# A change to a kernel

A Trainium2 kernel in raw Bass. Each change is traced through the code before it is run; then its result is given, and at the end why.

## The inputs

The reference program's inputs, by name, type and shape:

~~~text
x: float32 [3125, 128]
src: int32 [53125]
dst: int32 [53125]
edge_attr_32: float32 [53125, 32]
L0_gnn_Wq: float32 [128, 128]
L0_gnn_bq: float32 [128]
L0_gnn_Wk: float32 [128, 128]
L0_gnn_bk: float32 [128]
L0_gnn_Wv: float32 [128, 128]
L0_gnn_bv: float32 [128]
L0_gnn_We: float32 [32, 8]
L0_gnn_be: float32 [8]
L0_gnn_Wo: float32 [128, 128]
L0_gnn_bo: float32 [128]
L1_gnn_W: float32 [128, 128]
L1_gnn_b: float32 [128]
~~~

## The kernel

This version passes the check below. Parts that the changes do not touch are left out, as marked.

~~~python
from contextlib import ExitStack
import numpy as np
import concourse.bass as bass
from concourse import mybir
F32 = mybir.dt.float32
BF16 = mybir.dt.bfloat16
I32 = mybir.dt.int32
ALU = mybir.AluOpType
ACT = mybir.ActivationFunctionType
AX_X = mybir.AxisListType.X
P = 128
N = 3125
NT = 25
NPAD = NT * P
E = 53125
T = 13
GE = P * T
GROUPS = -(-E // GE)
H = 8
DH = 16
D = 128
EF = 32
C = H * (DH + 1)
HT = H * T
BIG = -1.0e30
EPS_LN = 1e-5
ATANH_MAX = 1.0 - 1e-5
SERIES_BELOW = 0.125
HI, LO = 50, 64
PCH = 5
CH = [(0, 4), (4, 8), (8, 12), (12, 13)]
NCH = len(CH)
TA = CH[2][1]
class Steps:
    def __init__(self, nc, eng, sem, base):
        self.nc, self.eng, self.sem, self.base, self.k = nc, eng, sem, base, 0
    def mark(self, ins):
        self.k += 1
        ins.then_inc(self.sem, 1)
    def sync(self):
        self.eng.wait_ge(self.sem, self.base + self.k)
    def then(self, ins):
        self.mark(ins)
        self.eng.wait_ge(self.sem, self.base + self.k)
    def check(self, total):
        assert self.k == total, (self.k, total)
def wait_apart(eng, sem, value, passed):
    if not isinstance(value, int):
        value = eng.to_reg(value)
    eng.wait_ge(*passed)
    eng.wait_ge(sem, value)
NA = 11
NB = 5
N1 = 13
SC = H + C + 1
TILES = GROUPS * T
NE = 14
NN = 2
NE1 = 1
NN1 = 13
def rsqrt(link, y, v, t):
    nc_v = link.nc.vector
    link.then(nc_v.tensor_scalar(y.bitcast(I32), v.bitcast(I32), 1, None, ALU.logical_shift_right))
    link.then(nc_v.tensor_scalar(y.bitcast(I32), y.bitcast(I32), -1.0, float(0x5F3759DF), ALU.mult, ALU.add))
    for _ in range(3):
        link.then(nc_v.tensor_tensor(t, y, y, ALU.mult))
        link.then(nc_v.scalar_tensor_tensor(out=t, in0=t, scalar=-0.5, in1=v, op0=ALU.mult, op1=ALU.mult))
        link.then(nc_v.scalar_tensor_tensor(out=y, in0=t, scalar=1.5, in1=y, op0=ALU.add, op1=ALU.mult))
def build(nc, x, src_t, dst_t, dst_before, dst_after, dst_first, attr, wqkv, bqkv, we, be, wo, bo, w1t, b1,
          ident_in, iota_in, imj_in, out):
    q_tab = nc.dram_tensor("q_tab", (NPAD, D), F32, kind="Internal").ap()
    kv_tab = nc.dram_tensor("kv_tab", (NPAD, 2 * D), F32, kind="Internal").ap()
    x2_tab = nc.dram_tensor("x2_tab", (NPAD, D + 1), F32, kind="Internal").ap()
    hs_tab = nc.dram_tensor("hs_tab", (NPAD, D), F32, kind="Internal").ap()
    dinv_tab = nc.dram_tensor("dinv_tab", (NPAD, 1), F32, kind="Internal").ap()
    od_tab = nc.dram_tensor("od_tab", (NPAD, 1), F32, kind="Internal").ap()
    state_tab = nc.dram_tensor("state_tab", (NPAD, SC), F32, kind="Internal").ap()
    sum_tab = nc.dram_tensor("sum_tab", (NPAD, D), F32, kind="Internal").ap()
    line_tab = nc.dram_tensor("line_tab", (2 * GROUPS, P), F32, kind="Internal").ap()
    with ExitStack() as ctx:
        def sb(name, shape, dt=F32):
            return ctx.enter_context(nc.sbuf_tensor(name, shape, dt))
        def pb(name, shape, dt=F32):
            return ctx.enter_context(nc.psum_tensor(name, shape, dt))
        def sem(name):
            return ctx.enter_context(nc.semaphore(name))
# ... lines 87 to 142 left out
        S = sb("S", [P, 2, T, P])
        ST = sb("ST", [P, 2, T, P])
# ... lines 145 to 160 left out
        R = sb("R", [P, 2, C + 1])
# ... lines 162 to 185 left out
        faults = sb("faults", [P, 1])
        faults_row = sb("faults_row", [1, P])
        orderly_i = sb("orderly_i", [1, 1], I32)
        e_query = kv[:, 0, 0, 0:D]
        e_kv = kv[:, 0, 1, :]
        e_old = kv[:, 0, 2, 0:SC]
        e_new = kv[:, 0, 3, 0:SC]
        e_prod = kv[:, 0, 4, 0:D]
        same_dst, same_src, far_dst, dst_rep, src_rep = [ST[:, 0, i, :] for i in range(5)]
        sc_rep = S[:, 0, 0:H, :]
        sc_seen = S[:, 1, 0:H, :]
        e_wv = wv[:, 0, :]
        e_attr = attr_s[0:EF, 0, 3, :]
        e_idx = sb("e_idx", [P, 2], I32)
        e_ids = sb("e_ids", [P, 2])
        e_sc = sb("e_sc", [P, H])
        e_max = sb("e_max", [P, H])
        e_exp = sb("e_exp", [P, 2, H])
        e_od = sb("e_od", [P, 2])
        ps_q = [pb(f"ps_q{i}", [P, 512]) for i in range(2)]
        ps_s = [pb(f"ps_s{i}", [P, 512]) for i in range(2)]
        ps_b = pb("ps_b", [P, 512])
        ps_r = pb("ps_r", [P, 512])
        ps_c = pb("ps_c", [P, 512])
        ps_f = pb("ps_f", [P, 512])
        p_bias = ps_c[:, 384:384 + HT]
        p_v1 = ps_b[0:H, 128:256]
        p_c1 = ps_b[:, 256:256 + H]
        p_v2 = ps_b[0:H, 288:416]
        p_c2 = ps_b[:, 416:416 + H]
        p_rc = ps_c[:, 0:C + 1]
        p_fb = ps_c[:, 256:256 + H]
        s_in = sem("s_in")
        s_w = sem("s_w")
        s_xin = [sem(f"s_xin{i}") for i in range(NT // PCH)]
        s_od_st = sem("s_od_st")
        s_line_st = sem("s_line_st")
        s_line = sem("s_line")
        s_pool0 = sem("s_pool0")
        s_dv0 = sem("s_dv0")
        s_reset = sem("s_reset")
        s_reset8 = sem("s_reset8")
        s_base = sem("s_base")
        s_part = sem("s_part")
        s_partT = sem("s_partT")
        s_partrow = sem("s_partrow")
        s_ber = sem("s_ber")
        s_zero = sem("s_zero")
        s_xn = sem("s_xn")
        s_xnT = sem("s_xnT")
        s_hT = sem("s_hT")
        s_qkvp = sem("s_qkvp")
        s_qkv = sem("s_qkv")
        s_tab = [sem(f"s_tab{i}") for i in range(2)]
        s_oh = sem("s_oh")
        s_hist = sem("s_hist")
        s_od = sem("s_od")
        s_idx = sem("s_idx")
        s_attr = [sem(f"s_attr{i}") for i in range(2)]
        s_qwin = [sem(f"s_qwin{i}") for i in range(2)]
        s_xwin = [sem(f"s_xwin{i}") for i in range(2)]
        s_kv = [[sem(f"s_kv{i}_{c}") for c in range(NCH)] for i in range(2)]
        s_S = sem("s_S")
        s_Sa = sem("s_Sa")
        s_Sab = sem("s_Sab")
        s_nloc = sem("s_nloc")
        s_stp = sem("s_stp")
        s_st = sem("s_st")
        s_qt = sem("s_qt")
        s_prod = sem("s_prod")
        s_bias = sem("s_bias")
        s_sc = sem("s_sc")
        s_v1 = sem("s_v1")
        s_v1T = sem("s_v1T")
        s_cf = sem("s_cf")
        s_cfT = sem("s_cfT")
        s_v2 = sem("s_v2")
        s_v2T = sem("s_v2T")
        s_cb = sem("s_cb")
        s_cbT = sem("s_cbT")
        s_dfac = sem("s_dfac")
        s_fac = sem("s_fac")
        s_facd = sem("s_facd")
        s_z = sem("s_z")
        s_p = sem("s_p")
        s_wv = sem("s_wv")
        s_agg = sem("s_agg")
        s_rc = sem("s_rc")
        s_R = sem("s_R")
        s_agn = sem("s_agn")
        s_agTp = sem("s_agTp")
        s_agT = sem("s_agT")
        s_o = sem("s_o")
        s_x2 = sem("s_x2")
        s_x2st = sem("s_x2st")
        s_xn2 = sem("s_xn2")
        s_xn2T = sem("s_xn2T")
        s_h2T = sem("s_h2T")
        s_h1 = sem("s_h1")
        s_nc = sem("s_nc")
        s_ln = sem("s_ln")
        s_dinv = sem("s_dinv")
        s_b1d = sem("s_b1d")
        s_hs = sem("s_hs")
        s_hsst = sem("s_hsst")
        s_dA = sem("s_dA")
        s_dB = sem("s_dB")
        s_dM = sem("s_dM")
        s_pad = sem("s_pad")
        s_x2l = [sem(f"s_x2l{i}") for i in range(NT // PCH)]
        s_odl = sem("s_odl")
        s_dvst = sem("s_dvst")
        s_odw = sem("s_odw")
        s_faults = sem("s_faults")
        s_faultsT = sem("s_faultsT")
        s_orderly = sem("s_orderly")
        s_idx1 = sem("s_idx1")
        s_xw1 = [sem(f"s_xw1{i}") for i in range(2)]
        s_g1 = [sem(f"s_g1{i}") for i in range(2)]
        s_S1 = sem("s_S1")
        s_agg1 = sem("s_agg1")
        s_R1 = sem("s_R1")
        s_ss1 = sem("s_ss1")
        s_zz1 = sem("s_zz1")
        s_norm1 = sem("s_norm1")
        s_th1 = sem("s_th1")
        s_y1 = sem("s_y1")
        s_yst = sem("s_yst")
        s_d1 = sem("s_d1")
        (s_e_blank, s_e_init, s_e_idx, s_e_attr, s_e_rep, s_e_repT, s_e_bias, s_e_sc, s_e_scT, s_e_z, s_e_exp, s_e_wv,
         s_e_sum, s_e_new, s_e_own) = (s_stp, s_st, s_qt, s_prod, s_bias, s_sc, s_v1, s_v1T, s_cf, s_cfT, s_v2, s_v2T,
                                       s_cb, s_cbT, s_dA)
        s_e_got = s_kv[0]
        s_e_put = s_attr
        (s_n_got, s_n_agn, s_n_agTp, s_n_agT, s_n_o, s_n_x2, s_n_put, s_n_own) = (
            s_xwin[0], s_agn, s_agTp, s_agT, s_o, s_x2, s_x2st, s_dB)
        (s_e_blank1, s_e_init1, s_e_idx1, s_e_put1, s_e_rep1, s_e_repT1, s_e_same1, s_e_sum1, s_e_new1, s_e_own1) = (
            s_dfac, s_fac, s_facd, s_z, s_p, s_wv, s_agg, s_agg1, s_rc, s_R1)
        s_e_got1 = s_g1
        (s_n_got1, s_n_z1, s_n_ss1, s_n_norm1, s_n_th1, s_n_y1, s_n_put1, s_n_own1) = (
            s_xw1[0], s_zz1, s_ss1, s_norm1, s_th1, s_y1, s_yst, s_d1)
        block = ctx.enter_context(nc.Block())
        def node_rows(tab):
            return tab.rearrange("(p n) d -> p n d", n=NT)
        turned = [ps_f, ps_c]
        def h1_of(i):
            bank = [ps_q[0], ps_q[1], ps_s[0], ps_s[1], ps_b, ps_r, turned[1]][i // 4]
            return bank[:, i % 4 * D:(i % 4 + 1) * D]
        def known(g):
            return isinstance(g, int)
        def orderly(eng, passed):
            wait_apart(eng, s_orderly, 1, passed)
            return eng.to_reg(eng.value_load(orderly_i[0:1, 0:1], min_val=0, max_val=1))
        @block.sync
        def _(sp):
            for c in range(NT // PCH):
                rows = slice(PCH * c, PCH * c + PCH)
                sp.dma_start(xt[:, rows, 0:D], node_rows(x)[:, rows, :]).then_inc(s_xin[c], 16)
            for dst, src in ((wqkv_s[:], wqkv), (bqkv_s[:], bqkv.partition_broadcast(P)), (ident[:], ident_in)):
                sp.dma_start(dst, src).then_inc(s_w, 16)
            for dst, src in ((iota[:], iota_in), (imj[:], imj_in),
                             (dst_i[:].rearrange("p g t -> p (g t)"), dst_t),
                             (src_i[:].rearrange("p g t -> p (g t)"), src_t),
                             (before_i[:], dst_before), (after_i[:], dst_after),
                             (first_i[:], dst_first.partition_broadcast(P)), (be_s[:], be), (wo_s[:], wo),
                             (bo_s[:], bo), (w1_s[:], w1t), (b1_s[:], b1.partition_broadcast(P))):
                sp.dma_start(dst, src).then_inc(s_in, 16)
            sp.wait_ge(s_pool0, 1)
            for k in range(4):
                sp.dma_start(we4[EF * k:EF * k + EF, H * k:H * k + H], we).then_inc(s_in, 16)
            for c in range(NT // PCH):
                sp.wait_ge(s_qkv, PCH * (c + 1))
                rows = slice(PCH * c, PCH * c + PCH)
                sp.dma_start(node_rows(q_tab)[:, rows, :], qkv[:, c % 2, :, 0:D]).then_inc(s_tab[c % 2], 16)
                sp.dma_start(node_rows(kv_tab)[:, rows, :], qkv[:, c % 2, :, D:3 * D]).then_inc(s_tab[c % 2], 16)
            sp.wait_ge(s_partrow, 2)
            sp.dma_start(line_tab, part_rows[:]).then_inc(s_line_st, 16)
            sp.wait_ge(s_line_st, 16)
            sp.dma_start(line[:], line_tab.partition_broadcast(H)).then_inc(s_line, 16)
            sp.wait_ge(s_base, 1)
            sp.wait_ge(s_tab[0], 32 * 3)
            sp.wait_ge(s_tab[1], 32 * 2)
            def base_of(g):
                return sp.value_load(base_i[0:1, g:g + 1] if known(g) else base_i[0:1, bass.ds(g, 1)],
                                     min_val=0, max_val=N - P)
            def load_edges(g, b):
                if not (known(g) and g < 2):
                    wait_apart(sp, s_bias, g - 1, (s_base, 1))
                sp.dma_start(attr_s[:, b, 0:3, :],
                             attr[bass.ds(g, 1), 0:3 * P, :].rearrange("o (k p) e -> p (o k) e", p=P)).then_inc(s_attr[b], 16)
                sp.dma_start(attr_s[0:EF, b, 3, :],
                             attr[bass.ds(g, 1), 3 * P:T * EF, :].rearrange("o p e -> p (o e)")).then_inc(s_attr[b], 16)
                w = base_of(g)
                if not (known(g) and g < 2):
                    wait_apart(sp, s_qt, NCH * (g - 1), (s_base, 1))
                sp.dma_start(qwin[:, b, :], q_tab[bass.ds(w, P), :]).then_inc(s_qwin[b], 16)
            def load_nodes(g, b):
                w = base_of(g)
                if not (known(g) and g < 2):
                    wait_apart(sp, s_x2, 2 * g - 2, (s_base, 1))
                sp.dma_start(xwin[:, b, 0:D], x[bass.ds(w, P), :]).then_inc(s_xwin[b], 16)
            def store_nodes(g, b):
                w = base_of(g)
                wait_apart(sp, s_x2, 2 * g + 2, (s_base, 1))
                if not (known(g) and g == 0):
                    wait_apart(sp, s_x2st, 16 * g, (s_base, 1))
                sp.dma_start(x2_tab[bass.ds(w, P), :], x2[:, b, :]).then_inc(s_x2st, 16)
            in_order = orderly(sp, (s_base, 1))
            with sp.If_eq(in_order, 1):
                load_edges(0, 0)
                load_edges(1, 1)
                load_nodes(0, 0)
                load_nodes(1, 1)
                sp.wait_ge(s_zero, 1)
                sp.dma_start(x2_tab[N:NPAD, :], zero_rows[:]).then_inc(s_pad, 16)
                with sp.Fori(1, GROUPS // 2) as n:
                    for b in range(2):
                        load_edges(2 * n + b, b)
                        store_nodes(2 * n + b - 2, b)
                        load_nodes(2 * n + b, b)
                store_nodes(GROUPS - 2, 0)
                sp.wait_ge(s_od, GROUPS)
                sp.dma_start(od_tab.rearrange("(h l) o -> h (l o)", l=LO), od_s[:]).then_inc(s_od_st, 16)
                sp.wait_ge(s_od_st, 16)
                sp.dma_start(od_t[:], od_tab.rearrange("(p n) o -> p (n o)", n=NT)).then_inc(s_odl, 16)
                store_nodes(GROUPS - 1, 1)
                sp.wait_ge(s_x2st, 16 * GROUPS)
                sp.wait_ge(s_pad, 16)
            with sp.Else():
                sp.wait_ge(s_e_blank, 3)
                for i in range(NT):
                    sp.dma_start(state_tab[P * i:P * i + P, :], e_new).then_inc(s_e_init, 16)
                sp.dma_start(od_tab.rearrange("(p n) o -> p (n o)", n=NT), od_t[:]).then_inc(s_e_init, 16)
                with sp.Fori(0, TILES) as k:
                    wait_apart(sp, s_e_idx, 2 * k + 2, (s_base, 1))
                    sp.dma_start(e_attr, attr.rearrange("g (t e) p -> (g t) e p", e=EF)[bass.ds(k, 1)]
                                 .rearrange("o e p -> e (o p)")).then_inc(s_e_attr, 16)
                sp.wait_ge(s_e_put[0], 16 * TILES)
                sp.wait_ge(s_e_put[1], 16 * TILES)
                with sp.Fori(0, NT) as n:
                    sp.dma_start(e_old, state_tab[bass.ds(n * P, P), :]).then_inc(s_n_got, 16)
                    sp.dma_start(e_kv[:, 0:D], x[bass.ds(n * P, P), :]).then_inc(s_n_got, 16)
                    wait_apart(sp, s_n_x2, 2 * n + 2, (s_base, 1))
                    sp.dma_start(x2_tab[bass.ds(n * P, P), :], x2[:, 0, :]).then_inc(s_n_put, 16)
                    wait_apart(sp, s_n_put, 16 * n + 16, (s_base, 1))
                sp.dma_start(od_t[:], od_tab.rearrange("(p n) o -> p (n o)", n=NT)).then_inc(s_odl, 16)
            for c in range(NT // PCH):
                rows = slice(PCH * c, PCH * c + PCH)
                sp.dma_start(xt[:, rows, :], node_rows(x2_tab)[:, rows, :]).then_inc(s_x2l[c], 16)
            sp.wait_ge(s_dinv, 1)
            sp.dma_start(dinv_tab.rearrange("(p n) o -> p (n o)", n=NT), dinv_t[:]).then_inc(s_dvst, 16)
            for c in range(NT // PCH):
                rows = slice(PCH * c, PCH * c + PCH)
                sp.wait_ge(s_hs, PCH * (c + 1))
                sp.dma_start(node_rows(hs_tab)[:, rows, :], hs_t[:, rows, :]).then_inc(s_hsst, 16)
            sp.wait_ge(s_dvst, 16)
            def load_window(g, b):
                w = base_of(g)
                if not (known(g) and g < 2):
                    wait_apart(sp, s_y1, g - 1, (s_base, 1))
                sp.dma_start(xwin[:, b, 0:D], x2_tab[bass.ds(w, P), 0:D]).then_inc(s_xw1[b], 16)
                sp.dma_start(xwin[:, b, D:D + 1], dinv_tab[bass.ds(w, P), :]).then_inc(s_xw1[b], 16)
            def store_out(g, b):
                w = base_of(g)
                wait_apart(sp, s_y1, g + 1, (s_base, 1))
                if not (known(g) and g == 0):
                    wait_apart(sp, s_yst, 16 * g, (s_base, 1))
                sp.dma_start(out[bass.ds(w, P), :], y_out[:, b, :]).then_inc(s_yst, 16)
            with sp.If_eq(in_order, 1):
                load_window(0, 0)
                load_window(1, 1)
                with sp.Fori(1, GROUPS // 2) as n:
                    for b in range(2):
# ... lines 459 to 468 left out
                def node_tile(n, rows=P):
                    sp.dma_start(e_old[:, 0:D], sum_tab[bass.ds(n * P, P), :]).then_inc(s_n_got1, 16)
                    sp.dma_start(xwin[:, 0, 0:D], x2_tab[bass.ds(n * P, P), 0:D]).then_inc(s_n_got1, 16)
                    sp.dma_start(xwin[:, 0, D:D + 1], dinv_tab[bass.ds(n * P, P), :]).then_inc(s_n_got1, 16)
                    wait_apart(sp, s_n_y1, n + 1, (s_base, 1))
                    sp.dma_start(out[bass.ds(n * P, rows), :], y_out[0:rows, 0, :]).then_inc(s_n_put1, 16)
                    wait_apart(sp, s_n_put1, 16 * n + 16, (s_base, 1))
# ... lines 476 to 479 left out
        def _(pool):
            nc.gpsimd.memset(we4[:], 0.0).then_inc(s_pool0, 1)
            pool.wait_ge(s_tab[0], 32 * 3)
            pool.wait_ge(s_tab[1], 32 * 2)
            def at(j):
                return bass.IndirectOffsetOnAxis(ap=e_idx[:, j:j + 1], axis=0)
            def gather(g, b):
                wait_apart(pool, s_idx, g + 1, (s_tab[0], 32 * 3))
                if not (known(g) and g < 2):
                    wait_apart(pool, s_wv, g - 1, (s_tab[0], 32 * 3))
                for c, (t0, t1) in enumerate(CH):
                    for t in range(t0, t1):
                        pool.indirect_dma_start(out=kv[:, b, t, :], out_offset=None, in_=kv_tab,
                                                in_offset=bass.IndirectOffsetOnAxis(ap=idx[:, b, t:t + 1], axis=0))\
                            .then_inc(s_kv[b][c], 16)
            in_order = orderly(pool, (s_tab[0], 32 * 3))
            with pool.If_eq(in_order, 1):
                gather(0, 0)
                gather(1, 1)
                with pool.Fori(1, GROUPS // 2) as n:
                    gather(2 * n, 0)
                    gather(2 * n + 1, 1)
            with pool.Else():
                pool.wait_ge(s_e_init, 16 * (NT + 1))
                with pool.Fori(0, TILES) as k:
                    wait_apart(pool, s_e_idx, 2 * k + 2, (s_tab[0], 32 * 3))
                    for i, (rows, tab, j) in enumerate(((e_query, q_tab, 0), (e_kv, kv_tab, 1), (e_old, state_tab, 0),
                                                        (e_od[:, 0:1], od_tab, 1))):
                        pool.indirect_dma_start(out=rows, out_offset=None, in_=tab, in_offset=at(j)).then_inc(s_e_got[i], 16)
                    wait_apart(pool, s_e_new, k + 1, (s_tab[0], 32 * 3))
                    pool.indirect_dma_start(out=state_tab, out_offset=at(0), in_=e_new, in_offset=None).then_inc(s_e_put[0], 16)
                    pool.indirect_dma_start(out=od_tab, out_offset=at(1), in_=e_od[:, 1:2], in_offset=None)\
                        .then_inc(s_e_put[1], 16)
            pool.wait_ge(s_hsst, 16 * (NT // PCH))
            def gather1(g, b):
                wait_apart(pool, s_idx1, g + 1, (s_tab[0], 32 * 3))
                if not (known(g) and g < 2):
                    wait_apart(pool, s_agg1, g - 1, (s_tab[0], 32 * 3))
                for t in range(T):
                    pool.indirect_dma_start(out=kv[:, b, t, 0:D], out_offset=None, in_=hs_tab,
                                            in_offset=bass.IndirectOffsetOnAxis(ap=idx[:, b, t:t + 1], axis=0))\
                        .then_inc(s_g1[b], 16)
            with pool.If_eq(in_order, 1):
                gather1(0, 0)
                gather1(1, 1)
                with pool.Fori(1, GROUPS // 2) as n:
                    gather1(2 * n, 0)
                    gather1(2 * n + 1, 1)
            with pool.Else():
                pool.wait_ge(s_e_init1, 16 * NT)
                with pool.Fori(0, TILES) as k:
                    wait_apart(pool, s_e_idx1, 2 * k + 2, (s_tab[0], 32 * 3))
                    pool.indirect_dma_start(out=e_kv[:, 0:D], out_offset=None, in_=hs_tab, in_offset=at(1)).then_inc(s_e_got1[0], 16)
                    pool.indirect_dma_start(out=e_old[:, 0:D], out_offset=None, in_=sum_tab, in_offset=at(0))\
                        .then_inc(s_e_got1[1], 16)
                    wait_apart(pool, s_e_new1, k + 1, (s_tab[0], 32 * 3))
                    pool.indirect_dma_start(out=sum_tab, out_offset=at(0), in_=e_new[:, 0:D], in_offset=None)\
                        .then_inc(s_e_put1, 16)
        @block.vector
        def _(dve):
            V = nc.vector
            pre = Steps(nc, dve, s_dv0, 0)
            pre.mark(V.memset(ones_row[:], 1.0))
            V.memset(zero_rows[:], 0.0).then_inc(s_zero, 1)
            pre.mark(V.memset(c1[:], BIG))
            pre.mark(V.memset(c2[:], BIG))
            pre.mark(V.memset(R[:], 0.0))
            pre.mark(V.memset(wv[:], 1.0))
            def set_idx(g, b, ready):
                V.tensor_copy(idx[:, b, :], src_i[:, g, :] if known(g) else
                              src_i[:, bass.ds(g, 1), :].rearrange("p g t -> p (g t)")).then_inc(ready, 1)
            def stats(st, arrived):
                for c in range(NT // PCH):
                    dve.wait_ge(arrived[c], 16)
                    for i in range(PCH * c, PCH * c + PCH):
                        st.mark(V.bn_stats(st6[:, i, :], xt[:, i, 0:D]))
                    if c:
                        for i in range(PCH * (c - 1), PCH * c):
                            st.mark(V.bn_aggr(mv[:, i, :], st6[:, i, :]))
                    st.sync()
                for i in range(NT - PCH, NT):
                    st.mark(V.bn_aggr(mv[:, i, :], st6[:, i, :]))
                st.sync()
            stats(pre, s_xin)
            pre.then(V.tensor_scalar(ve[:], mv[:, :, 1], EPS_LN, None, ALU.add))
            rsqrt(pre, rs_a[:], ve[:], rs_t[:])
            dve.wait_ge(s_w, 16 * 3)
            pre.mark(V.tensor_scalar(wqkv_s[:, 0:D], wqkv_s[:, 0:D], DH ** -0.5, None, ALU.mult))
            pre.then(V.tensor_scalar(bqkv_s[:, 0:D], bqkv_s[:, 0:D], DH ** -0.5, None, ALU.mult))
            def norm_tile(i):
                if i >= 4:
                    dve.wait_ge(s_xnT, i - 3)
                V.tensor_scalar(xn[:, i % 4, :], xt[:, i, 0:D], mv[:, i, 0:1], rs_a[:, i:i + 1],
                                ALU.subtract, ALU.mult).then_inc(s_xn, 1)
            def qkv_tile(i):
                c = i // PCH
                dve.wait_ge(s_qkvp, i + 1)
                if i % PCH == 0 and c >= 2:
                    dve.wait_ge(s_tab[c % 2], 32 * (c // 2))
                V.tensor_tensor(qkv[:, c % 2, i % PCH, :], ps_q[i % 2][:, 0:3 * D], bqkv_s[:],
                                ALU.add).then_inc(s_qkv, 1)
            for i in range(3):
                norm_tile(i)
            dve.wait_ge(s_in, 16 * 16)
            set_idx(0, 0, s_idx)
            set_idx(1, 1, s_idx)
            for i in range(3):
                norm_tile(i + 3)
                qkv_tile(i)
            GT3 = [P, GROUPS, T]
            pre.then(V.tensor_copy(first_f[:], first_i[:]))
            pre.then(V.tensor_scalar(base_f[:], first_f[:], float(N - P), None, ALU.min))
            V.tensor_copy(base_i[:], base_f[:]).then_inc(s_base, 1)
            pre.mark(V.memset(delta[:, 0:1], 0.0))
            pre.mark(V.tensor_tensor(delta[:, 1:], base_f[:, 1:], base_f[:, :-1], ALU.subtract))
            pre.mark(V.tensor_tensor(dloc[:], dst_i[:], base_f[:].unsqueeze(2).to_broadcast(GT3), ALU.subtract))
            pre.sync()
            pre.then(V.tensor_scalar(fwd_mask[:], dst_i[:], float(N), None, ALU.is_lt))
            c0, c1_, c2_, c3 = 0, GROUPS * (T - 1), GROUPS * T, 2 * GROUPS * T
            pre.mark(V.tensor_tensor(checks[:, c0:c1_].rearrange("p (g t) -> p g t", g=GROUPS),
                                     dst_i[:, :, 1:], dst_i[:, :, :-1], ALU.is_lt))
            pre.mark(V.tensor_tensor(checks[:, c1_:c2_], dst_i[:, :, 0], before_i[:], ALU.is_lt))
            pre.mark(V.scalar_tensor_tensor(out=checks[:, c2_:c3].rearrange("p (g t) -> p g t", g=GROUPS), in0=dloc[:],
                                            scalar=float(P - 1), in1=fwd_mask[:], op0=ALU.is_gt, op1=ALU.mult))
            pre.mark(V.tensor_scalar(checks[:, c3:c3 + GROUPS], delta[:], float(P), None, ALU.is_gt))
            pre.mark(V.tensor_scalar(checks[:, c3 + GROUPS:c3 + GROUPS + 1], base_f[:, 0:1], 0.0, None, ALU.is_gt))
            pre.then(V.tensor_scalar(checks[:, c3 + GROUPS + 1:], base_f[:, GROUPS - 1:], float(N - P), None, ALU.is_lt))
            V.tensor_reduce(faults[:], checks, AX_X, ALU.add).then_inc(s_faults, 1)
            for i in range(3, NT):
                if i + 3 < NT:
                    norm_tile(i + 3)
                qkv_tile(i)
                if i == 8:
                    dve.wait_ge(s_faultsT, 1)
                    pre.then(V.tensor_reduce(faults_row[:, 0:1], ps_b[0:1, 0:P], AX_X, ALU.add))
                    V.tensor_scalar(orderly_i[:], faults_row[:, 0:1], 0.5, None, ALU.is_lt).then_inc(s_orderly, 1)
            pre.mark(V.tensor_tensor(ofirst[:], first_f[:], base_f[:], ALU.subtract))
            pre.mark(V.tensor_tensor(part_reset[:, 0, :], dst_i[:, :, T - 1], before_i[:], ALU.not_equal))
            pre.mark(V.tensor_tensor(part_reset[:, 1, :], dst_i[:, :, 0], after_i[:], ALU.not_equal))
            pre.mark(V.tensor_tensor(fwd_reset[:, :, 1:], dst_i[:, :, 1:], dst_i[:, :, :-1], ALU.not_equal))
            pre.mark(V.memset(fwd_reset[:, :, 0:1], 1.0))
            pre.mark(V.tensor_tensor(bwd_reset[:, :, :-1], dst_i[:, :, 1:], dst_i[:, :, :-1], ALU.not_equal))
            pre.mark(V.memset(bwd_reset[:, :, T - 1:T], 1.0))
            pre.mark(V.tensor_tensor(fwd_mask[:], dst_i[:], before_i[:].unsqueeze(2).to_broadcast(GT3), ALU.not_equal))
            pre.then(V.tensor_tensor(bwd_mask[:], dst_i[:], after_i[:].unsqueeze(2).to_broadcast(GT3), ALU.not_equal))
            V.tensor_scalar(nloc[:], dloc[:], -1.0, None, ALU.mult).then_inc(s_nloc, 1)
            V.tensor_scalar(part_reset[:], part_reset[:], BIG, None, ALU.mult).then_inc(s_part, 1)
            V.tensor_scalar(fwd_reset[:], fwd_reset[:], BIG, None, ALU.mult).then_inc(s_reset, 1)
            V.tensor_scalar(bwd_reset[:], bwd_reset[:], BIG, None, ALU.mult).then_inc(s_reset, 1)
            pre.mark(V.tensor_scalar(fwd_mask[:], fwd_mask[:], BIG, None, ALU.mult))
            pre.then(V.tensor_scalar(bwd_mask[:], bwd_mask[:], BIG, None, ALU.mult))
            def col(tile, g):
                return tile[:, g:g + 1] if known(g) else tile[:, bass.ds(g, 1)]
            def col3(tile, g):
                return (tile[:, g:g + 1, :] if known(g) else tile[:, bass.ds(g, 1), :]).rearrange("p g t -> p (g t)")
            def one_hots(g, b, used, ready, t0=0):
                if not (known(g) and g < 2):
                    dve.wait_ge(used, g - 1)
                V.tensor_scalar(shift[:, b, :], imj[:], col(delta, g), None, ALU.is_equal).then_inc(ready, 1)
                V.tensor_tensor(S[:, b, t0:T, :], col3(dloc, g)[:, t0:T].unsqueeze(2).to_broadcast([P, T - t0, P]),
                                iota[:].unsqueeze(1).to_broadcast([P, T - t0, P]), ALU.is_equal).then_inc(ready, 1)
            one_hots(0, 0, None, s_S, TA)
            dve.wait_ge(s_partT, 1)
            V.tensor_copy(part_rows[0:GROUPS, :], ps_b[0:GROUPS, 0:P]).then_inc(s_partrow, 1)
            V.tensor_copy(part_rows[GROUPS:, :], ps_b[GROUPS:2 * GROUPS, 0:P][:, ::-1]).then_inc(s_partrow, 1)
            pre.mark(V.tensor_copy(rep_hi[:], iota[:, 0:LO].unsqueeze(2).to_broadcast([P, LO, T])))
            pre.then(V.tensor_scalar(part_i, src_i[:], 6, None, ALU.logical_shift_right))
            pre.then(V.tensor_copy(hi_f[:], part_i))
            pre.then(V.tensor_scalar(part_i, src_i[:], LO - 1, None, ALU.bitwise_and))
            pre.then(V.tensor_copy(lo_f[:], part_i))
            pre.mark(V.memset(od_s[:], 0.0))
            dve.wait_ge(s_reset8, 2 * H)
            dve.wait_ge(s_line, 16)
            def source_one_hots(g, b):
                if not (known(g) and g < 2):
                    dve.wait_ge(s_hist, g - 1)
                for oh, part, m in ((oh_hi, hi_f, HI), (oh_lo, lo_f, LO)):
                    V.tensor_tensor(oh[:, b], col3(part, g).unsqueeze(1).to_broadcast([P, m, T]),
                                    rep_hi[:, 0:m, :], ALU.is_equal).then_inc(s_oh, 1)
            def add_counts(g):
                dve.wait_ge(s_hist, g + 1)
                if not (known(g) and g == 0):
                    dve.wait_ge(s_od, g)
                V.tensor_tensor(od_s[:], od_s[:], ps_f[0:HI, 3 * D:3 * D + LO], ALU.add).then_inc(s_od, 1)
            def flat(tile):
                return tile[:].rearrange("p h t -> p (h t)")
            def reset8(tile, g):
                return (tile[:, g:g + 1] if known(g) else tile[:, bass.ds(g, 1)]).rearrange("p g h t -> p (g h t)")
            def lines(g):
                return (line[:, g:g + 1, :] if known(g) else line[:, bass.ds(g, 1), :]).rearrange("p g t -> p (g t)")
            def mask8(tile, g):
                return col3(tile, g).unsqueeze(1).to_broadcast([P, H, T])
            def scores(g, b, st):
                def product(c):
                    t0, t1 = CH[c]
                    w = t1 - t0
                    dve.wait_ge(s_kv[b][c], 16 * w * ((g - b) // 2 + 1) if known(g) else (g + (2 - b)) * (8 * w))
                    dve.wait_ge(s_qt, NCH * g + c + 1)
                    if c >= 2:
                        st.sync()
                    V.tensor_tensor(prod[:, c % 2, 0:w, :], kv[:, b, t0:t1, 0:D],
                                    ps_q[c % 2][:, 0:w * D].rearrange("p (t d) -> p t d", d=D), ALU.mult).then_inc(s_prod, 1)
                def per_head(c):
                    t0, t1 = CH[c]
                    dve.wait_ge(s_prod, NCH * g + c + 1)
                    st.mark(V.tensor_reduce(sc[:, :, t0:t1].rearrange("p h t -> p t h"),
                                            prod[:, c % 2, 0:t1 - t0, :].rearrange("p t (h d) -> p t h d", d=DH),
                                            AX_X, ALU.add))
                product(0)
                for c in range(NCH):
                    if c + 1 < NCH:
                        product(c + 1)
                    per_head(c)
                st.sync()
                dve.wait_ge(s_bias, g + 1)
                V.tensor_tensor(sc[:], sc[:], p_bias.rearrange("p (t h) -> p h t", h=H), ALU.add).then_inc(s_sc, 1)
                dve.wait_ge(s_sc, g + 1)
                V.tensor_tensor_scan(out=flat(f1), data0=reset8(fwd_reset8, g), data1=flat(sc), initial=BIG,
                                     op0=ALU.add, op1=ALU.max).then_inc(s_v1, 1)
            def scan_partitions(g, b, st):
                dve.wait_ge(s_v1T, g + 1)
                if not (known(g) and g < 2):
                    dve.wait_ge(s_cfT, g - 1)
                st.mark(V.tensor_copy(c1[:, b, 0:1], c1[:, 1 - b, P:P + 1]))
                V.tensor_tensor_scan(out=c1[:, b, 1:P + 1], data0=lines(g), data1=p_v1, initial=c1[:, 1 - b, P:P + 1],
                                     op0=ALU.add, op1=ALU.max).then_inc(s_cf, 1)
            def backward(g, b, st):
                dve.wait_ge(s_cfT, g + 1)
                st.then(V.tensor_tensor(tmp8[:], mask8(fwd_mask, g), p_c1.unsqueeze(2).to_broadcast([P, H, T]), ALU.add))
                st.then(V.tensor_tensor(f2[:], f1[:], tmp8[:], ALU.max))
                V.tensor_tensor_scan(out=flat(bx)[:, ::-1], data0=reset8(bwd_reset8, g), data1=flat(f2)[:, ::-1],
                                     initial=BIG, op0=ALU.add, op1=ALU.max).then_inc(s_v2, 1)
            def scan_partitions_back(g, b, st):
                if not (known(g) and g == 0):
                    dve.wait_ge(s_rc, g)
                st.mark(V.tensor_scalar(isf[:], iota[0:H, :], col(ofirst[0:H], g), None, ALU.is_equal))
                dve.wait_ge(s_v2T, g + 1)
                V.tensor_tensor_scan(out=c2[:, 0:P][:, ::-1], data0=lines(g + GROUPS), data1=p_v2[:, ::-1],
                                     initial=BIG, op0=ALU.add, op1=ALU.max).then_inc(s_cb, 1)
                dve.wait_ge(s_cb, g + 1)
                st.then(V.tensor_tensor(dfac[:], c1[:, b, 0:1], c2[:, 0:1], ALU.subtract))
                V.tensor_scalar(dfac[:], dfac[:], 0.0, None, ALU.min).then_inc(s_dfac, 1)
            def shifted(g, b, st):
                dve.wait_ge(s_cbT, g + 1)
                st.then(V.tensor_tensor(tmp8[:], mask8(bwd_mask, g), p_c2.unsqueeze(2).to_broadcast([P, H, T]), ALU.add))
                st.then(V.tensor_tensor(tmp8[:], bx[:], tmp8[:], ALU.max))
                V.tensor_tensor(z[:], sc[:], tmp8[:], ALU.subtract).then_inc(s_z, 1)
                dve.wait_ge(s_fac, g + 1)
                V.scalar_tensor_tensor(out=facd[:], in0=ident[0:H, 0:H], scalar=fac[:], in1=ident[0:H, 0:H],
                                       op0=ALU.mult, op1=ALU.subtract).then_inc(s_facd, 1)
            def weigh(g, b):
                dve.wait_ge(s_p, g + 1)
                w4 = wv[:, :, 0:C].rearrange("p t (h e) -> p t h e", e=DH + 1)
                V.tensor_tensor(w4[:, :, :, 0:DH], kv[:, b, :, D:2 * D].rearrange("p t (h d) -> p t h d", d=DH),
                                w4[:, :, :, DH:DH + 1].to_broadcast([P, T, H, DH]), ALU.mult).then_inc(s_wv, 1)
            def combine(g, b, st):
                dve.wait_ge(s_rc, g + 1)
                st.mark(V.tensor_scalar(fb[:], p_fb, 1.0, None, ALU.add))
                st.then(V.tensor_copy(R[:, b, C:C + 1], p_rc[:, C:C + 1]))
                st.then(V.tensor_tensor(R[:, b, 0:C].rearrange("p (h e) -> p h e", h=H),
                                        p_rc[:, 0:C].rearrange("p (h e) -> p h e", h=H),
                                        fb[:].unsqueeze(2).to_broadcast([P, H, DH + 1]), ALU.mult))
                V.tensor_tensor(R[:, b, :], R[:, b, :], ps_r[:, 0:C + 1], ALU.add).then_inc(s_R, 1)
                dve.wait_ge(s_R, g + 1)
                r3 = R[:, b, 0:C].rearrange("p (h e) -> p h e", h=H)
                st.then(V.tensor_scalar(rden[:].unsqueeze(2), r3[:, :, DH:DH + 1], 1e-10, None, ALU.add))
                st.then(V.reciprocal(rden[:], rden[:]))
                V.tensor_tensor(agn[:].rearrange("p (h d) -> p h d", h=H), r3[:, :, 0:DH],
                                rden[:].unsqueeze(2).to_broadcast([P, H, DH]), ALU.mult).then_inc(s_agn, 1)
            def new_rows(g, b):
                dve.wait_ge(s_o, g + 1)
                dve.wait_ge(s_xwin[b], 16 * ((g - b) // 2 + 1) if known(g) else (g + (2 - b)) * 8)
                if not (known(g) and g < 2):
                    dve.wait_ge(s_x2st, 16 * (g - 1))
                V.tensor_tensor(x2[:, b, 0:D], ps_f[:, D:2 * D], xwin[:, b, 0:D], ALU.add).then_inc(s_x2, 1)
                V.tensor_copy(x2[:, b, D:D + 1], R[:, b, C:C + 1]).then_inc(s_x2, 1)
            def square_norm(i):
                dve.wait_ge(s_xn2, i + 1)
                M_.mark(V.scalar_tensor_tensor(out=hsq[:, i % 2, :], in0=xn[:, i % 4, :], scalar=0.0, in1=xn[:, i % 4, :],
                                               op0=ALU.max, op1=ALU.mult, accum_out=ss_t[:, i:i + 1]))
            def step(g, b, edges=True, nodes=True, more=True, far=True):
                A = Steps(nc, dve, s_dA, NA * g)
                B = Steps(nc, dve, s_dB, NB * (g - 1))
# ... lines 763 to 767 left out
                if edges:
                    scan_partitions(g, b, A)
                    if more:
                        one_hots(g + 1, 1 - b, s_rc, s_S, TA)
                    if more:
                        source_one_hots(g + 1, 1 - b)
# ... lines 774 to 785 left out
            def tile_ids(k, st, idx_ready, rep_ready):
                V.tensor_copy(e_idx[:, 0:1], dst_i[:].rearrange("p g t -> p (g t)")[:, bass.ds(k, 1)]).then_inc(idx_ready, 1)
                V.tensor_copy(e_idx[:, 1:2], src_i[:].rearrange("p g t -> p (g t)")[:, bass.ds(k, 1)]).then_inc(idx_ready, 1)
                dve.wait_ge(idx_ready, 2 * k + 2)
                st.then(V.tensor_copy(e_ids[:], e_idx[:]))
                V.tensor_scalar(dst_rep, iota[:], 0.0, e_ids[:, 0:1], ALU.mult, ALU.add).then_inc(rep_ready, 1)
                V.tensor_scalar(src_rep, iota[:], 0.0, e_ids[:, 1:2], ALU.mult, ALU.add).then_inc(rep_ready, 1)
# ... lines 793 to 830 left out
            def node_tile(n):
                st = Steps(nc, dve, s_n_own, NN * n)
                dve.wait_ge(s_n_got, 32 * n + 32)
                old3 = e_old[:, H:H + C].rearrange("p (h e) -> p h e", h=H)
                st.then(V.tensor_scalar(rden[:].unsqueeze(2), old3[:, :, DH:DH + 1], 1e-10, None, ALU.add))
                st.then(V.reciprocal(rden[:], rden[:]))
                V.tensor_tensor(agn[:].rearrange("p (h d) -> p h d", h=H), old3[:, :, 0:DH],
                                rden[:].unsqueeze(2).to_broadcast([P, H, DH]), ALU.mult).then_inc(s_n_agn, 1)
                dve.wait_ge(s_n_o, n + 1)
                V.tensor_tensor(x2[:, 0, 0:D], ps_f[:, D:2 * D], e_kv[:, 0:D], ALU.add).then_inc(s_n_x2, 1)
                V.tensor_copy(x2[:, 0, D:D + 1], e_old[:, H + C:SC]).then_inc(s_n_x2, 1)
                st.check(NN)
            def edge_tile1(k):
                st = Steps(nc, dve, s_e_own1, NE1 * k)
                tile_ids(k, st, s_e_idx1, s_e_rep1)
                dve.wait_ge(s_e_repT1, k + 1)
                V.tensor_scalar(same_dst, ps_s[0][:, 0:P], e_ids[:, 0:1], None, ALU.is_equal).then_inc(s_e_same1, 1)
                for s_got in s_e_got1:
                    dve.wait_ge(s_got, 16 * k + 16)
                dve.wait_ge(s_e_sum1, k + 1)
                V.tensor_tensor(e_new[:, 0:D], e_old[:, 0:D], ps_r[:, 0:D], ALU.add).then_inc(s_e_new1, 1)
                dve.wait_ge(s_e_put1, 16 * k + 16)
# ... lines 853 to 891 left out
            M_ = Steps(nc, dve, s_dM, 0)
# ... lines 893 to 923 left out
            M_.then(V.scalar_tensor_tensor(out=t_, in0=lnv[:], scalar=-0.5, in1=ser, op0=ALU.mult, op1=ALU.add))
            M_.then(V.scalar_tensor_tensor(out=t_, in0=nc_, scalar=SERIES_BELOW, in1=t_, op0=ALU.is_lt, op1=ALU.mult))
            M_.then(V.scalar_tensor_tensor(out=at_, in0=lnv[:], scalar=0.5, in1=t_, op0=ALU.mult, op1=ALU.add))
            M_.then(V.tensor_tensor(a_, at_, y_, ALU.mult))
            M_.then(V.tensor_tensor(a_, a_, y2[:, 1, :], ALU.mult))
            dve.wait_ge(s_h1, NT)
            for i in range(NT):
                dve.wait_ge(s_b1d, i + 1)
                V.scalar_tensor_tensor(out=hs_t[:, i, :], in0=h1_of(i), scalar=a_[:, i:i + 1], in1=b1d[:, i % 2, :],
                                       op0=ALU.mult, op1=ALU.add).then_inc(s_hs, 1)
            V.memset(R[:, 1, :], 0.0).then_inc(s_R1, 1)
            v_, y_, t_, a_ = [sm1[:, i:i + 1] for i in range(4)]
            def out_rows(g, b, more=True):
                st = Steps(nc, dve, s_d1, N1 * g)
                dve.wait_ge(s_agg1, g + 1)
                V.tensor_copy(R[:, b, 0:D], [ps_r, ps_c][b][:, 0:D]).then_inc(s_R1, 1)
                dve.wait_ge(s_R1, g + 2)
                dve.wait_ge(s_xw1[b], 32 * ((g - b) // 2 + 1) if known(g) else (g + (2 - b)) * 16)
                V.tensor_scalar(agn[:], R[:, b, 0:D], xwin[:, b, D:D + 1], None, ALU.mult).then_inc(s_zz1, 1)
                if more:
                    one_hots(g + 2, b, s_agg1, s_S1)
                    dve.wait_ge(s_g1[b], 16 * T * ((g - b) // 2 + 1) if known(g) else (g + (2 - b)) * (8 * T))
                    set_idx(g + 2, b, s_idx1)
# ... lines 947 to 974 left out
        def _(act):
            A = nc.scalar
# ... lines 977 to 984 left out
            def one_hots(g, b, chunks):
                if 0 in chunks and not (known(g) and g < 2):
                    act.wait_ge(s_agg, g - 1)
                for c in chunks:
                    t0, t1 = CH[c]
                    for t in range(t0, t1):
                        A.activation(S[:, b, t, :], iota[:], ACT.Abs, bias=nloc[:, g, t:t + 1] if known(g) else
                                     nloc[:, bass.ds(g, 1), t:t + 1].rearrange("p g t -> p (g t)")).then_inc(s_Sab, 1)
                    act.wait_ge(s_Sab, TA * g + t1)
                    A.activation(S[:, b, t0:t1, :], S[:, b, t0:t1, :], ACT.Relu, bias=1.0, scale=-1.0).then_inc(s_Sa, 1)
            def turn_copies(g, b, chunks):
                if 0 in chunks and not (known(g) and g < 2):
                    act.wait_ge(s_qt, NCH * (g - 1))
                for c in chunks:
                    t0, t1 = CH[c]
                    w = (t1 - t0) * P
                    act.wait_ge(s_stp, NCH * g + c + 1)
                    A.copy(ST[:, b, t0:t1, :].rearrange("p t e -> p (t e)"), ps_s[c % 2][:, 0:w]).then_inc(s_st, 1)
            def agg_copy(g):
                act.wait_ge(s_agTp, g + 1)
                if not (known(g) and g == 0):
                    act.wait_ge(s_o, g)
                A.copy(agT[:], ps_f[:, 0:D]).then_inc(s_agT, 1)
            def edge_part(g, b):
                act.wait_ge(s_dfac, g + 1)
                A.activation(fac[:], dfac[:], ACT.Exp).then_inc(s_fac, 1)
                act.wait_ge(s_z, g + 1)
                if not (known(g) and g == 0):
                    act.wait_ge(s_agg, g)
                A.activation(wv[:, :, 0:C].rearrange("p t (h e) -> p h t e", e=DH + 1)[:, :, :, DH], z[:], ACT.Exp)\
                    .then_inc(s_p, 1)
            def step(g, b, nodes=True, more=True):
                if more:
                    one_hots(g + 1, 1 - b, (0, 1))
                    turn_copies(g + 1, 1 - b, (0,))
                if nodes:
                    agg_copy(g - 1)
                if more:
                    one_hots(g + 1, 1 - b, (2,))
                    turn_copies(g + 1, 1 - b, (1,))
                edge_part(g, b)
                if more:
                    turn_copies(g + 1, 1 - b, (2, 3))
# ... lines 1028 to 1062 left out
            def norm_part(g):
                act.wait_ge(s_zz1, g + 1)
                A.activation(hsq[:, 0, :], agn[:], ACT.Square, accum_out=ss[:]).then_inc(s_ss1, 1)
                act.wait_ge(s_norm1, g + 1)
                A.activation(th[:], nrm[:], ACT.Tanh).then_inc(s_th1, 1)
# ... lines 1068 to 1080 left out
        def _(pe):
            M = nc.tensor
            pe.wait_ge(s_w, 16 * 3)
            def turn_tile(i):
                pe.wait_ge(s_xn, i + 1)
                if i >= 2:
                    pe.wait_ge(s_hT, i - 1)
                M.transpose(ps_s[i % 2][:, 0:D], xn[:, i % 4, :], ident[:]).then_inc(s_xnT, 1)
# ... lines 1089 to 1102 left out
            def turn(g, b, chunks):
                for c in chunks:
                    t0, t1 = CH[c]
                    if t1 <= TA:
                        pe.wait_ge(s_Sa, (NCH - 1) * g + c + 1)
                    else:
                        pe.wait_ge(s_S, 2 * g + 2)
                    if not (known(g) and g == 0 and c < 2):
                        pe.wait_ge(s_st, NCH * g + c - 1)
                    for t in range(t0, t1):
                        mm = M.transpose(ps_s[c % 2][:, (t - t0) * P:(t - t0 + 1) * P], S[:, b, t, :], ident[:])
                    mm.then_inc(s_stp, 1)
            def bias(g, b, parts):
                if 0 in parts:
                    if not (known(g) and g == 0):
                        pe.wait_ge(s_sc, g)
                    M.matmul(p_bias, ones_row[:], be_r[:].rearrange("p t h -> p (t h)"), start=True, stop=False)
                    pe.wait_ge(s_attr[b], 32 * ((g - b) // 2 + 1) if known(g) else (g + (2 - b)) * 16)
                for k in parts:
                    r, w = (P, 4 * H) if k < 3 else (EF, H)
                    mm = M.matmul(p_bias[:, 4 * H * k:4 * H * k + w], attr_s[0:r, b, k, :], we4[0:r, 0:w],
                                  start=False, stop=k == 3)
                if 3 in parts:
                    mm.then_inc(s_bias, 1)
            def query(g, b, chunks):
                if 0 in chunks:
                    pe.wait_ge(s_qwin[b], 16 * ((g - b) // 2 + 1) if known(g) else (g + (2 - b)) * 8)
                for c in chunks:
                    t0, t1 = CH[c]
                    pe.wait_ge(s_st, NCH * g + c + 1)
                    if not (known(g) and g == 0 and c < 2):
                        pe.wait_ge(s_prod, NCH * g + c - 1)
                    for t in range(t0, t1):
                        mm = M.matmul(ps_q[c % 2][:, (t - t0) * D:(t - t0 + 1) * D], ST[:, b, t, :], qwin[:, b, :],
                                      start=True, stop=True)
                    mm.then_inc(s_qt, 1)
            def window_sums(g, b, bias_read=True):
                pe.wait_ge(s_wv, g + 1)
                for t in range(T):
                    mm = M.matmul(ps_r[:, 0:C + 1], S[:, b, t, :], wv[:, t, :], start=(t == 0), stop=(t == T - 1))
                mm.then_inc(s_agg, 1)
                if not (known(g) and g == 0):
                    pe.wait_ge(s_R, g)
                if bias_read:
                    pe.wait_ge(s_sc, g + 2)
                M.matmul(p_rc, shift[:, b, :], R[:, 1 - b, :], start=True, stop=True)
                pe.wait_ge(s_facd, g + 1)
                M.matmul(p_fb, isf[:], facd[:], start=True, stop=True).then_inc(s_rc, 1)
            def step(g, b, edges=True, nodes=True, more=True):
                if edges:
# ... lines 1153 to 1226 left out
            def turn_node(i):
                pe.wait_ge(s_xn2, i + 1)
                if i >= 2:
                    pe.wait_ge(s_h2T, i - 1)
                M.transpose(turned[i % 2][:, 0:D], xn[:, i % 4, :], ident[:]).then_inc(s_xn2T, 1)
# ... lines 1232 to 1237 left out
            def sums(g, b):
                pe.wait_ge(s_S1, 2 * g + 2)
                pe.wait_ge(s_g1[b], 16 * T * ((g - b) // 2 + 1) if known(g) else (g + (2 - b)) * (8 * T))
                bank = [ps_r, ps_c][b]
                for t in range(T):
                    M.matmul(bank[:, 0:D], S[:, b, t, :], kv[:, b, t, 0:D], start=(t == 0), stop=False)
                pe.wait_ge(s_R1, g + 1)
                M.matmul(bank[:, 0:D], shift[:, b, :], R[:, 1 - b, 0:D], start=False, stop=True).then_inc(s_agg1, 1)
            with pe.If_eq(in_order, 1):
                sums(0, 0)
# ... lines 1248 to 1258 left out
def kernel(**inputs):
# ... lines 1260 to 1262 left out
    def filled(v, rows, value=0):
        full = np.full((rows,) + v.shape[1:], value, v.dtype)
        full[:len(v)] = v
        return full
    def lanes(v):
        return v.reshape(GROUPS, P, T).transpose(1, 0, 2)
# ... lines 1269 to 1271 left out
    before = np.concatenate([np.full(1, -1, np.int32), runs[:-1, T - 1]]).reshape(GROUPS, P).T
    after = np.concatenate([runs[1:, 0], np.full(1, -1, np.int32)]).reshape(GROUPS, P).T
# ... lines 1274 to 1291 left out
    aps = {k: nc.dram_tensor(f"in_{k}", v.shape, mybir.dt.from_np(v.dtype), kind="ExternalInput").ap()
           for k, v in ins.items()}
    out = nc.dram_tensor("out", (N, D), F32, kind="ExternalOutput").ap()
# ... lines 1295 to 1298 left out
~~~

## The check

Each version is built for the chip and then run in the instruction-level simulator with its race detector on. The run must end, and the outputs must be finite and agree with the reference within bounds. A version can fail by a data race, a semaphore race, a deadlock, NaN or inf, wrong values, a read of memory that it has not written, or a refusal by the build. The simulator fills memory that was never written with NaN and refuses most reads of bytes that still belong to an earlier tile.

## Change 1, to the kernel above

~~~diff
--- before.py
+++ after.py
@@ -612,7 +612,7 @@
                 if i == 8:
                     dve.wait_ge(s_faultsT, 1)
                     pre.then(V.tensor_reduce(faults_row[:, 0:1], ps_b[0:1, 0:P], AX_X, ALU.add))
-                    V.tensor_scalar(orderly_i[:], faults_row[:, 0:1], 0.5, None, ALU.is_lt).then_inc(s_orderly, 1)
+                    V.tensor_scalar(orderly_i[:], faults_row[:, 0:1], -1.0, None, ALU.is_lt).then_inc(s_orderly, 1)
             pre.mark(V.tensor_tensor(ofirst[:], first_f[:], base_f[:], ALU.subtract))
             pre.mark(V.tensor_tensor(part_reset[:, 0, :], dst_i[:, :, T - 1], before_i[:], ALU.not_equal))
             pre.mark(V.tensor_tensor(part_reset[:, 1, :], dst_i[:, :, 0], after_i[:], ALU.not_equal))
~~~

### Trace

1. The diff has one hunk. In the vector block, at `i == 8` of the `for i in range(3, NT)` loop, the immediate of the compare that writes `orderly_i` goes from 0.5 to -1.0. Touched: `orderly_i` ([1, 1], I32), its source `faults_row[:, 0:1]`, and the increment of `s_orderly`, which stays. No shape, bank or semaphore count changes.

2. The value now written. `faults` is `V.tensor_reduce(faults[:], checks, AX_X, ALU.add)`, and every entry of `checks` comes from `is_lt`, `is_gt`, or `is_gt` times a 0/1 mask, so each is 0 or 1. The sum per partition is at least 0; the row sum over `ps_b[0:1, 0:P]` is at least 0. `is_lt` against -1.0 is therefore 0 for every input. Before, zero faults gave 1. The load `eng.value_load(orderly_i[0:1, 0:1], min_val=0, max_val=1)` accepts 0.

3. Who reads it. `orderly(eng, passed)` waits `s_orderly` at 1 and loads the register; sync and pool use it at `If_eq(in_order, 1)`, and PE shows `with pe.If_eq(in_order, 1)`. All engines read the same word after the same increment, so all go to Else together. The change thus forces the general edge-by-edge path. The question is whether that path gives the right result on any input, and whether it ends.

4. Is the fallback correct for ordered input? On sync, `wait_ge(s_e_blank, 3)`, then 25 stores of `e_new` into `state_tab` and one of `od_t` into `od_tab`: 26 DMAs, 416 on `s_e_init`. Pool waits `16 * (NT + 1)` = 416. These agree.

5. Tile loop, k = 0: `tile_ids` increments `idx_ready` twice; sync and pool wait `2 * k + 2` = 2. Pool gathers query, kv, old state and od, each 16 on `s_e_got[i]`, with i from 0 to 3; `s_kv[0]` has NCH = 4 semaphores, enough. Pool then waits `s_e_new` at 1 and scatters to `state_tab` and `od_tab`, 16 on each `s_e_put`. At k = 1, waits of 4 and 2. At the last tile k = TILES - 1: GROUPS = ceil(53125 / 1664) = 32, TILES = 416; sync waits `16 * TILES` = 6656 on each put. The counts agree.

6. Could the next gather of `state_tab` pass the previous scatter? The pool's own wait is only on `s_e_idx` at 2k+2. The sister function prints `dve.wait_ge(s_e_put1, 16 * k + 16)` at its end, so `tile_ids(k + 1)` follows the scatter. The first-layer twin `edge_tile` is left out; it is not guessed at.

7. Duplicate scatter indices within one tile: the Trainium skill's DMA page says a repeated row keeps one writer's data. In this path `dst_rep` and `same_dst` exist so that edges with one destination add the same total, and `src_rep` and `same_src` so that edges with one source do; `same_dst` compares ids and the matmul sums by it, so duplicates carry equal rows. Whichever write lands, the value is right.

8. Padding edges: destinations at or above N are allowed by `fwd_mask ... is_lt N`. NPAD = 3200, and `state_tab`, `sum_tab` and `od_tab` have NPAD rows. The padded ids from `kernel` are in left-out lines.

9. Node loop: `x[bass.ds(n * P, P), :]` at n = 24 reads rows 3072 to 3199. If x held only N = 3125 this would run past, but `node_rows(x)` rearranges with n=NT, `"(p n) d -> p n d"`, and its loads fill all P partitions of `xt`, which takes P * 25 = 3200 rows, so x is padded. `out` has N rows, and `node_tile(n, rows=P)` takes a rows argument, whose last call is left out.

10. Semaphores shared by the paths: `s_e_blank` is `s_stp`, `s_e_idx` is `s_qt`, `s_n_got` is `s_xwin[0]`, used by the ordered branch only inside If. Could preamble work increment one? `one_hots(0, 0, None, s_S, TA)` increments `s_S`, not aliased. `s_dfac`, `s_fac`, `s_R1` as `s_e_own1`: `V.memset(R[:, 1, :], 0.0).then_inc(s_R1, 1)` increments `s_R1` before the second layer, in both branches if it sits at top level. Then `Steps(nc, dve, s_e_own1, NE1 * k)` would start from one too many: at k = 0 the wait of 1 passes on the memset alone.

11. Whether step 10 bites: in `edge_tile1`, `st.then(V.tensor_copy(e_ids[:], e_idx[:]))` waits `s_R1` at k + 1. The memset line's indentation is that of `M_` code and of `def out_rows`, so it stands outside any If. With `s_R1` at 1, the wait meets before the copy completes, and the next `V.tensor_scalar(dst_rep, ..., e_ids[:, 0:1] ...)` reads `e_ids` unordered. 12. Looking for a closer to step 11: the printed `wait_ge(idx_ready, 2 * k + 2)` precedes the copy, so it does not cover it. At k = 200 the semaphore already stands at 201 from the memset plus 200 copies, and the wait is for 201; at k = 415 it stands at 416 and the wait is for 416. No trip covers its own copy. The Trainium skill's VectorE page states that without a semaphore a `[P,1]` operand used by the next op can be stale. The later reader that writes `dst_rep` is also the source of the matmul input `same_dst`, so wrong ids would follow from stale ones.

13. Weighing: the fallback is meant to be general and its printed counts agree in the first layer, so the forced branch could give the right result and end. The printed fault is the surplus increment on `s_R1`, which leaves `e_ids` written and read with no effective wait in the second layer, a data race on every schedule that the detector sees. Deadlock does not show, since extra counts only release waits early. The left-out second-layer lines leave some doubt. The forecast is a data race on `e_ids`.

Verdict before the run: it fails with a data race (chance of passing: 37 in 100).

### Result

The version failed with a data race.

~~~text
RaceCondition: Single-core race (core 0)
READ(e_ids) without proper synchronization with prior op WRITE(e_ids) which is DVE instruction #10459, but this READ is only synchronized with DVE instructions through #10458.
Prior Instruction I-2964 : DVE TensorCopy wait:S[s_facd]>=R[DVE_tmp_2961] out=[dt.float32@e_ids_set:[[2, 128], [1, 2]]] in=[dt.int32@e_idx_set:[[2, 128], [1, 2]]]  update:S[s_R1]++1
Current Instruction I-2968 : DVE TensorScalarPtr wait:S[s_R1]>=R[DVE_tmp_2965] out=[dt.float32@ST_set+384:[[3328, 128], [1, 128]]] in=[dt.float32@iota_set:[[128, 128], [1, 128]], 0, dt.float32@e_ids_set:[[2, 128], [1, 1]]] op0=AluOpType.mult reverse0=False op1=AluOpType.add reverse1=False apply_transpose=False is_tensor_scalar_addr=False is_scalar_tensor_tensor=False is_tensor_tensor_scan=False negate_second_output=False  update:S[s_p]++1
~~~

## Trying a fix

Steps 10 and 11 found this fault: prior I-2964 copies into `e_ids` and increments `s_R1`; current I-2968 waits on `s_R1` yet is synchronized only through #10458, not #10459. The repair here counts the memset's increment in the base of `edge_tile1`, leaving the ordered branch's counts alone.

~~~diff
--- before.py
+++ after.py
@@ -842,5 +842,5 @@
                 st.check(NN)
             def edge_tile1(k):
-                st = Steps(nc, dve, s_e_own1, NE1 * k)
+                st = Steps(nc, dve, s_e_own1, NE1 * k + 1)
                 tile_ids(k, st, s_e_idx1, s_e_rep1)
                 dve.wait_ge(s_e_repT1, k + 1)
~~~

With base `NE1 * k + 1`, the wait after the copy asks for k + 2: the memset, k earlier copies and this copy. The value is reachable, 417 at the last tile, so no deadlock follows from it. `NE1` and the forced fallback stay. The remaining risk is a second fault in the left-out second-layer edge or node lines that this early race hid; the printed counts there agree, so a pass is more likely. Chance of passing: 77 in 100.

The patched version passed the check.

The pass confirms that the new base closes the race and that the forced fallback ends with right values for this input; the patched version was not run on a chip. It cures the fault, since each wait now needs its own copy. It gives up no overlap or part of the change. The base now relies on the memset's one increment. The forecast's agreement of second-layer counts rested partly on left-out lines.

## Why change 1 failed

A wait for at least a count covers its own instruction only if the count includes every increment of that semaphore that is ordered neither after the wait nor after the increments that the wait counts. `s_e_own1` is an alias of `s_R1`, which the memset raises by 1 before the loop. Before the change the fallback loop did not run: with this input orderly, `orderly_i` was 1.

A chip is exposed: the Trainium skill's VectorE page measures a `[P,1]` operand read stale by the next op without a semaphore, and `e_ids[:, 0:1]` is such an operand. Not run on a chip.

The trace in hindsight. Steps 10 to 12 decided it, and their counts are right. Step 11's reading of the memset as outside any If rested on indentation across left-out lines; the message and the pass with a base one higher support it. Steps 6 to 9 rested partly on left-out `edge_tile` and `kernel`, step 7 partly on a reading of how the sums are formed. The patched version takes the same fallback, and its pass settles that both layers, the scatters and the node loops end with right values in the simulator for this input. It settles nothing about duplicate scatter rows on a chip.

To carry over. When a change flips the constant that selects a runtime branch, recount the newly taken branch's aliased semaphores from the value that earlier shared code leaves in them, because an uncounted increment leaves every wait on that semaphore in the loop short by one.
